# A change to a kernel

A Trainium2 kernel in raw Bass. Each change is traced through the code before it is run; then its result is given, and at the end why.

## The inputs

The reference program's inputs, by name, type and shape:

~~~text
x: float32 [16, 128, 128]
ctx_1024: float32 [16, 128, 128]
fside_BxS2_0: float32 [16, 128]
itok_BxS2_0_7: int32 [16, 128]
mask_BxS2_bf0: bool [16, 128]
L0_attn_w_qkv: float32 [128, 384]
L0_attn_w_out: float32 [128, 128]
L0_xattn_Wq: float32 [128, 128]
L0_xattn_Wk_b: float32 [8, 128, 128]
L0_xattn_Wv_b: float32 [8, 128, 128]
L0_xattn_Wo: float32 [128, 128]
L0_xattn_bo: float32 [128]
L0_ffn_in_proj_w: float32 [384, 128]
L0_ffn_in_proj_b: float32 [384]
L0_ffn_out_proj_w: float32 [128, 128]
L0_ffn_out_proj_b: float32 [128]
L0_ffn_ln1_g: float32 [128]
L0_ffn_ln1_b: float32 [128]
L0_ffn_ln2_g: float32 [128]
L0_ffn_ln2_b: float32 [128]
L0_ffn_wg: float32 [128, 8]
L0_ffn_w1: float32 [8, 128, 512]
L0_ffn_b1: float32 [8, 512]
L0_ffn_w2: float32 [8, 512, 128]
L0_ffn_b2: float32 [8, 128]
~~~

## The kernel

This version passes the check below. Parts that the changes do not touch are left out, as marked.

~~~python
import numpy as np
import concourse.bass as bass
from concourse import mybir
from contextlib import ExitStack
B, S, D = 16, 128, 128
H, HD = 16, 8
NBUCKET = 8
MH, MHD = 4, 32
# ... lines 9 to 21 stand in the diff
    T = 2 * B
    nloads = [0]
    NPOS = S // B
    st = ExitStack()
    with st:
        def sb(name, shape, dt=f32):
            return st.enter_context(nc.sbuf_tensor(name, shape, dt))
        def sem(name):
            return st.enter_context(nc.semaphore(name))
        w_qkv_sb = sb("w_qkv_sb", [128, 3 * D])
        w_out_sb = sb("w_out_sb", [128, 2, D])
        wq_sb = sb("wq_sb", [128, D])
        wkv_sb = sb("wkv_sb", [128, NBUCKET, 2 * D])
        bo_row = sb("bo_row", [1, D])
        ones_row = sb("ones_row", [1, 128])
        inw_sb = sb("inw_sb", [128, 3 * D])
        inb_col = sb("inb_col", [128, 3])
        ow_sb = sb("ow_sb", [128, D])
        ob_row = sb("ob_row", [1, D])
        ln_rows = sb("ln_rows", [128, 4, D])
        wg_sb = sb("wg_sb", [128, E])
        w1t_sb = sb("w1t_sb", [128, E, FC, D])
        w2_sb = sb("w2_sb", [128, E, FC, D])
# ... lines 45 to 52 stand in the diff
        batchof = sb("batchof", [128, B])
        x_sb = sb("x_sb", [128, B, D])
        ctx_sb = sb("ctx_sb", [128, B, S])
        itok_i = sb("itok_i", [128, B, S], mybir.dt.int32)
        itok_bf = sb("itok_bf", [128, B, S], bf16)
        onehot = sb("onehot", [128, NBUCKET, B, S], bf16)
        tk = sb("tk", [128, B, S])
# ... lines 60 to 65 stand in the diff
        minus_half = sb("minus_half", [128, 1])
# ... lines 67 to 73 stand in the diff
        k4 = sb("k4", [128, 2, QUADS, S], f32r)
        vaug = sb("vaug", [128, 2, H, 32])
        p_sb = sb("p_sb", [128, 2, QUADS, QUADS, S])
        m_sb = sb("m_sb", [128, 2, QUADS, QUADS])
        pT = sb("pT", [128, 2, QUADS, QUADS, S])
        oT = sb("oT", [128, QUADS, S])
        rden = sb("rden", [128, QUADS, QUADS])
        o_sb = sb("o_sb", [128, D])
        ofT = sb("ofT", [128, S])
        free = onehot[:, :, :, :].rearrange("p e b s -> p (e b s)").bitcast(f32)
        spans = [free[:, i * B * S:(i + 1) * B * S].rearrange("p (b s) -> p b s", b=B) for i in range(4)]
        y0T, qT, kT, aT = spans
        y0 = itok_i[:, :, :].bitcast(f32)
        y1 = tk[:, :, :]
        y1T = pad_big[:, :, :]
# ... lines 89 to 95 stand in the diff
        crep = sb("crep", [128, D])
        st16 = sb("st16", [128, B, 6])
        mv16 = sb("mv16", [128, B, 2])
# ... lines 99 to 133 stand in the diff
        assert len(names) == len(set(names))
        s = {n: sem(n) for n in names}
        block = st.enter_context(nc.Block())
        def late(k, n=0):
            return not isinstance(k, int) or n <= k < T
        def layer_of(k, layer):
            return layer if not isinstance(k, int) else int(k >= B)
        def batch(k, layer):
            return k - B if layer_of(k, layer) else k
# ... lines 143 to 163 stand in the diff
            sp.dma_start(ctx_sb[:, :, :], ctxT.rearrange("b d s -> d b s")).then_inc(s["ctx_in"], 16)
            sp.dma_start(tk[:, :, :], fside.partition_broadcast(128)).then_inc(s["ctx_in"], 16)
            sp.dma_start(tq[:, :], fsideT).then_inc(s["ctx_in"], 16)
            sp.dma_start(wq_sb[:, :], wq).then_inc(s["xw_in"], 16)
# ... lines 168 to 184 left out
        def _(dve):
            dve.memset(ones_row[:, :], 1.0).then_inc(s["ones_ready"], 1)
            dve.memset(vaug[:, :, :, :], 1.0).then_inc(s["ones_ready"], 1)
# ... lines 188 to 194 stand in the diff
                if isinstance(t, int):
                    dve.wait_ge(s["bn_step"], 2 * t + 1)
                    if t >= 1:
                        dve.wait_ge(s["xn_ready"], t)
# ... lines 199 to 202 left out
                dve.tensor_scalar(veps[:, :], mv[:, 1:2], EPS, None, ALU.add).then_inc(s["veps_ready"], 1)
            def norm_rows(t, layer):
                dve.wait_ge(s["pow_done"], t + 1)
                if late(t, 1):
# ... lines 207 to 216 stand in the diff
                dve.tensor_copy(ks[:, :, 0, :, :].bitcast(f32r), k).then_inc(s["hi_done"], 1)
                dve.wait_ge(s["hi_done"], 2 * h + 1)
# ... lines 219 to 236 stand in the diff
                dve.reciprocal(rden[:, :, :], o4[:, :, :, HD]).then_inc(s["den_done"], 1)
                dve.wait_ge(s["den_done"], o + 1)
                if late(o, 1):
                    dve.wait_ge(s["fT_done"], o)
                dve.tensor_tensor(o_sb[:, :].rearrange("p (r j c) -> p r j c", r=QUADS, j=QUADS),
                                  o4[:, :, :, 0:HD],
                                  rden[:, :, :].unsqueeze(3).broadcast_to([128, QUADS, QUADS, HD]),
                                  ALU.mult).then_inc(s["o_ready"], 1)
# ... lines 245 to 287 stand in the diff
            dve.tensor_copy(crepT[:, :, :], cT[:, :].unsqueeze(1).broadcast_to([128, B, E])).then_inc(s["crepT_ready"], 1)
            dve.wait_ge(s["resid_done"], T)
            with dve.Fori(0, B) as b:
                dve.bn_stats(st16[:, b, :], x_sb[:, b, :]).then_inc(s["st_step"], 1)
# ... lines 292 to 305 left out
            def mha_sum(n):
                dve.wait_ge(s["f_exped"], n + 1)
                dve.tensor_reduce(dsum[:, n, :], p_sb[:, (n // 4) % 2, n % 4, :, :], AX.X, ALU.add).then_inc(s["f_sum"], 1)
                dve.wait_ge(s["f_sum"], n + 1)
                dve.reciprocal(drec[:, n, :], dsum[:, n, :]).then_inc(s["f_drec"], 1)
            def variances(i, k):
                for u in range(2):
                    dve.bn_aggr(mv2[:, u, :], st2[:, u, :]).then_inc(s["mv_step"], 1)
# ... lines 314 to 327 stand in the diff
            with dve.Fori(0, B // 2) as i:
                for u in range(2):
                    b = 2 * i + u
                    dve.wait_ge(s["f_proj_done"], b + 1)
# ... lines 332 to 398 left out
        def _(pool):
            pool.wait_ge(s["ones_ready"], 5)
            def mask_part(part):
                if part == 0:
                    pool.wait_ge(s["ctx_in"], 16 * 5)
                    ins = pool.tensor_tensor(tk[:, :, :], tk[:, :, :],
                                             tq[:, :].unsqueeze(2).broadcast_to([128, B, S]), ALU.subtract)
# ... lines 406 to 451 stand in the diff
            def mha_divide(n):
                p_unit = p_sb[:, (n // 4) % 2, n % 4, :, :]
                pool.wait_ge(s["f_drec"], n + 1)
# ... lines 455 to 468 stand in the diff
                    pool.tensor_tensor(rs2[:, u:u + 1], ve2[:, u:u + 1], minus_half[:, :], ALU.pow).then_inc(s["pow_done"], 1)
            pool.wait_ge(s["crep_copied"], 1)
            pool.wait_ge(s["ffn_w_in"], 16 * nloads[0])
            pool.wait_ge(s["f_pT_done"], 4 * MH)
# ... lines 473 to 477 left out
            with pool.Fori(0, B // 2) as i:
# ... lines 479 to 489 left out
                for u in range(2):
                    pool.wait_ge(s["veps_ready"], T + B + 2 * i + u + 1)
                    pool.tensor_tensor(rs2[:, u:u + 1], ve2[:, u:u + 1], minus_half[:, :], ALU.pow).then_inc(s["pow_done"], 1)
        @block.scalar
# ... lines 494 to 555 stand in the diff
                act.copy(mexp[:, 4 * i:4 * i + 4, :], quad[2 + i]).then_inc(s["m_copied"], 1)
            act.wait_ge(s["crep_done"], 1)
            act.copy(crep[:, :], bank[4][:, 0:128]).then_inc(s["crep_copied"], 1)
            act.wait_ge(s["cm_ready"], B)
# ... lines 560 to 570 left out
            def mha_pT_copy(n):
# ... lines 572 to 575 left out
                if n % 4 == 3:
                    i = n // 4
                    act.wait_ge(s["f_pv_done"], i + 1)
                    act.activation(aT[:, :, 4 * NPOS * i:4 * NPOS * (i + 1)].rearrange("p b (r j) -> p r b j", r=QUADS),
# ... lines 580 to 588 stand in the diff
                mha_pT_copy(n)
            with act.Fori(0, B // 2) as i:
                for u in range(2):
# ... lines 592 to 594 left out
            act.wait_ge(s["route_step"], 3)
            act.activation(lg[:, :, :], r_a[:, :, :], ACT.Exp).then_inc(s["gexp_ready"], 1)
            act.wait_ge(s["gkT_done"], 1)
# ... lines 598 to 615 stand in the diff
                if late(p, 1) or j >= 2:
                    pe.wait_ge(s["pT_copied"], 4 * p + j - 1)
                for r in range(QUADS):
                    mm = pe.transpose(bank[4 + j % 2][:, r * S:(r + 1) * S], p_sb[:, u, j, r, :], ident[:, :])
# ... lines 620 to 646 stand in the diff
                        pe.wait_ge(s["split_done"], 2 * h)
# ... lines 648 to 675 stand in the diff
                    for r in range(QUADS):
                        mm = pe.transpose(quad[1][:, r, :], ks[:, 4 * r:4 * r + 4, :, :, :]
                                          .rearrange("p j b a d -> p (j b a d)"), ident[:, :])
# ... lines 679 to 691 stand in the diff
                    if late(p, 1):
                        pe.wait_ge(s["oT_copied"], p)
                    for r in range(QUADS):
                        for j in range(QUADS):
# ... lines 696 to 709 stand in the diff
                                   start=(c == 0), stop=(c == FC - 1))
                if e % 4 == 3:
                    mm.then_inc(s["m_done"], 1)
            pe.wait_ge(s["pT_copied"], 4 * T)
            for e in range(E):
                for c in range(FC):
                    mm = pe.matmul(bank[4][:, e:e + 1], w2_sb[:, e, c, :], b1t_sb[:, c, e:e + 1],
# ... lines 717 to 721 left out
            for b in range(B):
                pe.wait_ge(s["y0_ready"], b + 1)
                if b % 4 == 0 and b >= 8:
                    pe.wait_ge(s["f_xT_copied"], b // 4 - 1)
                mm = pe.transpose(quad[(b // 4) % 2][:, b % 4, :], y0[:, b, :], ident[:, :])
                if b % 4 == 3:
                    mm.then_inc(s["f_xT_done"], 1)
# ... lines 729 to 734 stand in the diff
                    pe.wait_ge(s["kT_ready"], i - 1)
                for a in range(2):
                    pe.matmul(bank[2 * (i % 2) + a], inw_sb[:, a * D:(a + 1) * D], y0T[:, 4 * i:4 * i + 4, :],
                              start=True, stop=True).then_inc(s["qk_done"], 1)
                for g in range(4 * i, 4 * i + 4):
                    mm = pe.matmul(quad[4 + i][:, g % 4, :], y0T[:, g, :], inw_sb[:, 2 * D:3 * D], start=True, stop=True)
# ... lines 741 to 744 left out
            def mha_pT_unit(n):
# ... lines 746 to 748 left out
                for r in range(QUADS):
                    mm = pe.transpose(quad[4 + n % 2][:, r, :], p_sb[:, (n // 4) % 2, n % 4, r, :], ident[:, :])
                mm.then_inc(s["f_pT_done"], 1)
                if n % 4 == 3:
# ... lines 753 to 756 left out
                    for r in range(QUADS):
                        for j in range(MH):
                            mm = pe.matmul(quad[6][32 * j:32 * j + 32, r, :], vM[:, 4 * i + r, MHD * j:MHD * (j + 1)],
                                           pT[:, i % 2, j, r, :], start=True, stop=True, skip_group_check=True)
                    mm.then_inc(s["f_pv_done"], 1)
# ... lines 762 to 771 stand in the diff
            for n in range(4 * MH - 4, 4 * MH):
                mha_pT_unit(n)
            pe.wait_ge(s["aT_ready"], 4)
# ... lines 775 to 797 left out
            for b in range(B):
# ... lines 799 to 801 left out
                for a in range(2):
                    mm = pe.matmul(bank[2 * u + a], y1T[:, b, :], mexp[:, 4 * a:4 * a + 4, :], start=True, stop=True)
# ... lines 804 to 810 left out
def kernel(**inputs):
# ... lines 812 to 817 left out
    bf = ml_dtypes.bfloat16
    p = _np.arange(128)
    arrays = {
# ... lines 821 to 841 left out
        "w1t": a["L0_ffn_w1"].transpose(0, 2, 1),
        "b1t": a["L0_ffn_b1"].T,
# ... lines 844 to 851 stand in the diff
    }
    arrays = {k: _np.ascontiguousarray(v) for k, v in arrays.items()}
# ... lines 854 to 860 left out
~~~

## The check

Each version is built for the chip and then run in the instruction-level simulator with its race detector on. The run must end, and the outputs must be finite and agree with the reference within bounds. A version can fail by a data race, a semaphore race, a deadlock, NaN or inf, wrong values, a read of memory that it has not written, or a refusal by the build. The simulator fills memory that was never written with NaN and refuses most reads of bytes that still belong to an earlier tile.

## Change 1, to the kernel above

~~~diff
--- before.py
+++ after.py
@@ -9,13 +9,13 @@
 E, FF = 8, 512
 CAP = B * S // E
 EPS = 1e-5
-NEG = -float(2 ** 100)
+MASKED = float(2 ** 100)
 QUADS = 4
-LAGS = 5
+LAGS = 4
 PEEL = 6
 def decoder_kernel(nc, x, ctxT, fside, fsideT, itok, pad, w_qkv, w_out, wq, wkv, wo, bo,
                    inw, inb, ow, ob, g1, be1, g2, be2, wg, w1t, b1t, w2, b2t,
-                   c_ident, c_causal, c_samepos, c_before, c_rank, c_batchof, out):
+                   c_ident, c_ident_bf, c_causal, c_samepos, c_before, c_rank, c_batchof, out):
     f32, f32r, bf16 = mybir.dt.float32, mybir.dt.float32r, mybir.dt.bfloat16
     ALU, ACT, AX = mybir.AluOpType, mybir.ActivationFunctionType, mybir.AxisListType
     FC = FF // 128
@@ -45,8 +45,9 @@
         b1t_sb = sb("b1t_sb", [128, FC, E])
         b2t_sb = sb("b2t_sb", [128, E])
         ident = sb("ident", [128, 128])
-        causal = sb("causal", [128, 128])
-        samepos = sb("samepos", [128, 128])
+        causal = sb("causal", [128, 128], bf16)
+        ident_bf = sb("ident_bf", [128, 128], bf16)
+        samepos = sb("samepos", [128, 128], bf16)
         before = sb("before", [128, 128], bf16)
         ones_bf = sb("ones_bf", [128, 128], bf16)
         rank = sb("rank", [128, B, E])
@@ -60,6 +61,8 @@
         tq = sb("tq", [128, B])
         pad_words = sb("pad_words", [128, B, S // 4], mybir.dt.int32)
         pad_big = sb("pad_big", [128, B, S])
+        xmask = pad_big[:, :, :].rearrange("p b s -> p (b s)").bitcast(bf16)[:, 0:B * S]\
+            .rearrange("p (b s) -> p b s", b=B)
         stats = sb("stats", [128, 6])
         mv = sb("mv", [128, 2])
         veps = sb("veps", [128, 1])
@@ -67,7 +70,8 @@
         rstd = sb("rstd", [128, 1])
         xn = sb("xn", [128, D])
         xnT = sb("xnT", [128, S])
-        cm = sb("cm", [128, 2, NBUCKET, S])
+        cm = sb("cm", [128, NBUCKET, S])
+        kv_sb = sb("kv_sb", [128, B, 2, D])
         qs = sb("qs", [128, H, 2, 2, HD])
         ks = sb("ks", [128, H, 2, 2, HD])
         q4 = sb("q4", [128, 2, QUADS, S], f32r)
@@ -89,7 +93,7 @@
         vM = ctx_sb[:, :, :]
         prod = pT[:, :, :, :, :].rearrange("p u j r q -> p u (j r q)")[:, :, 0:E * D]\
             .rearrange("p u (e d) -> p u e d", e=E)
-        mexp = sb("mexp", [128, E, D])
+        mexp = cm[:, :, :]
         cT = sb("cT", [128, E])
         cblk = p_sb[:, 0, :, :, :].rearrange("p j r k -> p (j r) k")
         crepT = sb("crepT", [128, B, E])
@@ -99,35 +103,36 @@
         ve16 = sb("ve16", [128, B])
         half16 = sb("half16", [128, B])
         rs16 = sb("rs16", [128, B])
-        dsum = sb("dsum", [128, 4 * MH, QUADS])
-        drec = sb("drec", [128, 4 * MH, QUADS])
-        lg = sb("lg", [128, B, E])
-        r_a = sb("r_a", [128, B, E])
-        r_b = sb("r_b", [128, B, E])
-        r_m = sb("r_m", [128, B])
-        r_s = sb("r_s", [128, B])
-        pick = sb("pick", [128, B, E])
-        cum = sb("cum", [128, B + 1, E])
+        spare = kv_sb[:, :, :, :].rearrange("p b a d -> p (b a d)")
+        used = [0]
+        def over_kv(n, *dims):
+            used[0] += n
+            part = spare[:, used[0] - n:used[0]]
+            return part.rearrange("p (a b) -> p a b", b=dims[0]) if dims else part
+        dsum = over_kv(4 * MH * QUADS, QUADS)
+        drec = over_kv(4 * MH * QUADS, QUADS)
+        lg, r_a, r_b = (over_kv(B * E, E) for _ in range(3))
+        r_m, r_s = over_kv(B), over_kv(B)
+        pick = over_kv(B * E, E)
+        cum = over_kv((B + 1) * E, E)
+        gk = over_kv(B * E, E)
+        gkT = over_kv(128)
         pick_bf = sb("pick_bf", [128, B, E], bf16)
         cum_bf = sb("cum_bf", [128, B, E], bf16)
-        gk = sb("gk", [128, B, E])
-        gkT = sb("gkT", [128, 128])
         st2 = sb("st2", [128, 2, 6])
         mv2 = sb("mv2", [128, 2, 2])
         ve2 = sb("ve2", [128, 2])
         rs2 = sb("rs2", [128, 2])
-        z = sb("z", [128, 2, D])
-        w = sb("w", [128, 2, D])
+        z, w = over_kv(2 * D, D), over_kv(2 * D, D)
         ps = st.enter_context(nc.psum_tensor("ps", [128, 8, 512], f32))
         bank = [ps[:, i, :] for i in range(8)]
         quad = [b.rearrange("p (r k) -> p r k", r=QUADS) for b in bank]
-        names = """consts_in x_in attn_w_in ctx_in xw_in ffn_w_in ones_ready bn_step veps_ready pow_done xn_ready
+        names = """consts_in x_in x_rest_in wqkv_in attn_w_in ctx_in xw_in ffn_w_in ones_ready bn_step veps_ready pow_done xn_ready
             xT_done xnT_copied qkv_done hi_done split_done v_copied q4T_done q4_copied k4T_done k4_copied
-            s_done added maxed subbed exped pT_done pT_copied pv_done oT_copied o4_done den_done o_ready
-            fT_done fT_copied proj_done resid_done onehot_step mask_step cm_ready stored
+            s_done least_ready exped wq_ready w_ffq_ready pT_done pT_copied pv_done oT_copied o4_done den_done o_ready
+            fT_done fT_copied proj_done resid_done onehot_step mask_step cm_ready kv_done kv_copied stored
             m_done m_copied cT_done cT_ready crepT_ready crep_done crep_copied st_step mv_step ve_ready rs_ready
-            y0_ready f_xT_done f_xT_copied qk_done qT_ready kT_ready v_done v_ready f_s_done f_added f_maxed
-            f_subbed f_exped f_sum f_drec f_divided f_pT_done f_pT_copied f_pv_done aT_ready f_proj_done
+            y0_ready f_xT_done f_xT_copied qk_done qT_ready kT_ready v_done v_ready f_s_done f_least_ready f_exped f_sum f_drec f_divided f_pT_done f_pT_copied f_pv_done aT_ready f_proj_done
             z_ready w_ready wg_step y1_ready y1T_done y1T_copied logits_done route_step shifted gexp_ready
             cum_ready place_done gk_ready gkT_done gkT_copied cblk_ready xb_ready ffn_done bias_done gated
             tree_step tree_done y2_stats y2_w out_rows""".split()
@@ -143,21 +148,22 @@
         def pipeline(e, step):
             for layer in range(2):
                 for t in range(layer * B, layer * B + PEEL):
-                    step(t, t % 2, layer)
+                    step(t, t % 2, layer, t // 2)
                 with e.Fori((layer * B + PEEL) // 2, (layer + 1) * B // 2) as i:
-                    step(2 * i, 0, layer)
-                    step(2 * i + 1, 1, layer)
+                    step(2 * i, 0, layer, i)
+                    step(2 * i + 1, 1, layer, i)
             for t in range(T, T + LAGS):
-                step(t, t % 2, 1)
+                step(t, t % 2, 1, t // 2)
         def bcast(v):
-            return v[:, :].unsqueeze(2).broadcast_to([128, B, E])
+            return v.unsqueeze(2).broadcast_to([128, B, E])
         @block.sync
         def _(sp):
             sp.dma_start(x_sb[:, 0:4, :], x[0:4].rearrange("b s d -> s b d")).then_inc(s["x_in"], 16)
             sp.dma_start(ident[:, :], c_ident).then_inc(s["consts_in"], 16)
-            sp.dma_start(w_qkv_sb[:, :], w_qkv).then_inc(s["attn_w_in"], 16)
+            sp.dma_start(w_qkv_sb[:, :], w_qkv).then_inc(s["wqkv_in"], 16)
             sp.dma_start(causal[:, :], c_causal).then_inc(s["consts_in"], 16)
-            sp.dma_start(x_sb[:, 4:B, :], x[4:B].rearrange("b s d -> s b d")).then_inc(s["x_in"], 16)
+            sp.dma_start(ident_bf[:, :], c_ident_bf).then_inc(s["consts_in"], 16)
+            sp.dma_start(x_sb[:, 4:B, :], x[4:B].rearrange("b s d -> s b d")).then_inc(s["x_rest_in"], 16)
             sp.dma_start(w_out_sb[:, 0, :], w_out).then_inc(s["attn_w_in"], 16)
             sp.dma_start(itok_i[:, :, :], itok.partition_broadcast(128)).then_inc(s["ctx_in"], 16)
             sp.dma_start(pad_words[:, :, :], pad.partition_broadcast(128)).then_inc(s["ctx_in"], 16)
@@ -188,7 +194,10 @@
             dve.memset(minus_half[:, :], -0.5).then_inc(s["ones_ready"], 1)
             dve.memset(half16[:, :], -0.5).then_inc(s["ones_ready"], 1)
             dve.memset(ones_bf[:, :], 1.0).then_inc(s["ones_ready"], 1)
-            dve.wait_ge(s["x_in"], 32)
+            dve.wait_ge(s["wqkv_in"], 16)
+            dve.tensor_scalar(w_qkv_sb[:, 0:D], w_qkv_sb[:, 0:D], -HD ** -0.5, None, ALU.mult)\
+               .then_inc(s["wq_ready"], 1)
+            dve.wait_ge(s["x_in"], 16)
             def norm_stats(t, layer):
                 dve.bn_stats(stats[:, :], x_sb[:, batch(t, layer), :]).then_inc(s["bn_step"], 1)
             def norm_variance(t):
@@ -207,10 +216,14 @@
                     dve.wait_ge(s["xT_done"], t)
                 dve.tensor_scalar(xn[:, :], x_sb[:, batch(t, layer), :], mv[:, 0:1], rstd[:, :],
                                   ALU.subtract, ALU.mult).then_inc(s["xn_ready"], 1)
-            def split(h):
+            def split(h, layer):
                 dve.wait_ge(s["qkv_done"], h + 1)
-                heads = bank[0][:, 0:2 * D].rearrange("p (a h d) -> p a h d", a=2, d=HD)
-                q, k = (heads[:, i, :, :].unsqueeze(2).broadcast_to([128, H, 2, HD]) for i in range(2))
+                q, k = bank[0][:, 0:D], bank[0][:, D:2 * D]
+                if layer_of(h, layer):
+                    dve.wait_ge(s["kv_copied"], 2 * (h - B) + 1)
+                    k = kv_sb[:, h - B, 0, :]
+                q, k = (a.rearrange("p (h d) -> p h d", d=HD).unsqueeze(2).broadcast_to([128, H, 2, HD])
+                        for a in (q, k))
                 if late(h, 1):
                     dve.wait_ge(s["k4T_done"], h)
                 dve.tensor_copy(qs[:, :, :, 0, :].bitcast(f32r), q).then_inc(s["hi_done"], 1)
@@ -219,18 +232,16 @@
                 dve.tensor_tensor(qs[:, :, :, 1, :], q, qs[:, :, :, 0, :], ALU.subtract).then_inc(s["split_done"], 1)
                 dve.wait_ge(s["hi_done"], 2 * h + 2)
                 dve.tensor_tensor(ks[:, :, 1, :, :], k, ks[:, :, 0, :, :], ALU.subtract).then_inc(s["split_done"], 1)
-            def unit(c, j, u, layer):
-                mask = tk[:, batch(c, layer), :] if layer_of(c, layer) else causal[:, :]
-                if isinstance(c, int) and c == B and j == 0:
-                    dve.wait_ge(s["mask_step"], 4)
+            def unit(c, j, u):
+                dve.wait_ge(s["s_done"], 4 * c + j + 1)
                 if j == 0 and late(c, 2):
-                    dve.wait_ge(s["pT_done"], 4 * c - 4)
-                dve.wait_ge(s["s_done"], 4 * c + j + 1)
-                dve.tensor_tensor(p_sb[:, u, j, :, :], quad[2 + j % 2],
-                                  mask.unsqueeze(1).broadcast_to([128, QUADS, S]), ALU.add)\
-                   .then_inc(s["added"], 1)
-                dve.wait_ge(s["added"], 4 * c + j + 1)
-                dve.tensor_reduce(m_sb[:, u, j, :], p_sb[:, u, j, :, :], AX.X, ALU.max).then_inc(s["maxed"], 1)
+                    dve.wait_ge(s["exped"], 4 * c - 4)
+                dve.tensor_reduce(m_sb[:, u, j, :], quad[2 + j % 2], AX.X, ALU.min).then_inc(s["least_ready"], 1)
+            def k4_copy(h, u):
+                dve.wait_ge(s["k4T_done"], h + 1)
+                if late(h, 2):
+                    dve.wait_ge(s["s_done"], 4 * h - 4)
+                dve.tensor_copy(k4[:, u, :, :], quad[1]).then_inc(s["k4_copied"], 1)
             def divide(o):
                 dve.wait_ge(s["o4_done"], o + 1)
                 o4 = bank[7].rearrange("p (r j c) -> p r j c", r=QUADS, j=QUADS)
@@ -245,43 +256,50 @@
             def residual(f, layer):
                 dve.wait_ge(s["proj_done"], f + 1)
                 rows = x_sb[:, batch(f, layer), :]
-                dve.tensor_tensor(rows, rows, bank[1][:, 128:256], ALU.add).then_inc(s["resid_done"], 1)
-            def buckets(e0, e1):
-                for e in range(e0, e1):
-                    dve.tensor_scalar(onehot[:, e, :, :], itok_bf[:, :, :], float(e), None, ALU.is_equal)\
-                       .then_inc(s["onehot_step"], 1)
-            def step(t, u, layer):
-                h, c, o, f = t - 1, t - 2, t - 4, t - 5
+                dve.tensor_tensor(rows, rows, bank[7][:, D:2 * D], ALU.add).then_inc(s["resid_done"], 1)
+            def step(t, u, layer, pair):
+                h, c, o = t - 1, t - 2, t - 4
+                if isinstance(t, int) and t == 4:
+                    dve.wait_ge(s["x_rest_in"], 16)
+                if isinstance(t, int) and t == B:
+                    dve.wait_ge(s["xw_in"], 64)
+                    dve.tensor_scalar(wq_sb[:, :], wq_sb[:, :], -HD ** -0.5, None, ALU.mult)\
+                       .then_inc(s["wq_ready"], 1)
                 if late(t):
                     norm_stats(t, layer)
                 if late(c):
-                    unit(c, 0, u, layer)
+                    unit(c, 0, u)
+                if late(o):
+                    divide(o)
                 if late(t):
                     norm_variance(t)
-                if late(h):
-                    split(h)
-                if late(c):
-                    unit(c, 1, u, layer)
-                if late(f):
-                    residual(f, layer)
+                if late(c):
+                    unit(c, 1, u)
+                if late(h):
+                    split(h, layer)
                 if late(t):
                     norm_rows(t, layer)
                 if late(c):
-                    unit(c, 2, u, layer)
+                    unit(c, 2, u)
+                if late(h):
+                    k4_copy(h, 1 - u)
+                if late(c):
+                    unit(c, 3, u)
                 if late(o):
-                    divide(o)
-                if late(c):
-                    unit(c, 3, u, layer)
-                if isinstance(t, int) and t == 2:
+                    residual(o, layer)
+                if isinstance(t, int) and t == 0:
                     dve.wait_ge(s["ctx_in"], 16 * 5)
                     dve.tensor_copy(itok_bf[:, :, :], itok_i[:, :, :]).then_inc(s["onehot_step"], 1)
-                    dve.tensor_scalar(pad_big[:, :, :], pad_words[:, :, :].bitcast(mybir.dt.uint8), -NEG, None, ALU.mult)\
-                       .then_inc(s["onehot_step"], 1)
+                    dve.tensor_scalar(pad_big[:, :, :], pad_words[:, :, :].bitcast(mybir.dt.uint8), -MASKED, None,
+                                      ALU.mult).then_inc(s["onehot_step"], 1)
                     dve.wait_ge(s["onehot_step"], 1)
-                if isinstance(t, int) and t in (3, 4):
-                    buckets(4 * (t - 3), 4 * (t - 2))
+                    for e in range(NBUCKET):
+                        dve.tensor_scalar(onehot[:, e, :, :], itok_bf[:, :, :], float(e), None, ALU.is_equal)\
+                           .then_inc(s["onehot_step"], 1)
             pipeline(dve, step)
             dve.wait_ge(s["ffn_w_in"], 16 * nloads[0])
+            dve.tensor_scalar(inw_sb[:, 0:D], inw_sb[:, 0:D], -MHD ** -0.5, None, ALU.mult).then_inc(s["w_ffq_ready"], 1)
+            dve.tensor_scalar(inb_col[:, 0:1], inb_col[:, 0:1], -MHD ** -0.5, None, ALU.mult).then_inc(s["w_ffq_ready"], 1)
             dve.wait_ge(s["cT_done"], 1)
             dve.tensor_tensor(cT[:, :], bank[4][:, 0:E], b2t_sb[:, :], ALU.add).then_inc(s["cT_ready"], 1)
             dve.wait_ge(s["cT_ready"], 1)
@@ -314,14 +332,9 @@
                     dve.wait_ge(s["mv_step"], B * (k + 1) + 2 * i + u + 1)
                     dve.tensor_scalar(ve2[:, u:u + 1], mv2[:, u, 1:2], EPS, None, ALU.add).then_inc(s["veps_ready"], 1)
             for n in range(4 * MH):
-                scores = p_sb[:, (n // 4) % 2, n % 4, :, :]
-                if n >= 8:
-                    dve.wait_ge(s["f_pT_done"], n - 7)
                 dve.wait_ge(s["f_s_done"], n + 1)
-                dve.tensor_tensor(scores, quad[n % 4], samepos[:, :].unsqueeze(1).broadcast_to([128, QUADS, 128]), ALU.add)\
-                   .then_inc(s["f_added"], 1)
-                dve.wait_ge(s["f_added"], n + 1)
-                dve.tensor_reduce(m_sb[:, (n // 4) % 2, n % 4, :], scores, AX.X, ALU.max).then_inc(s["f_maxed"], 1)
+                dve.tensor_reduce(m_sb[:, (n // 4) % 2, n % 4, :], quad[n % 4], AX.X, ALU.min)\
+                   .then_inc(s["f_least_ready"], 1)
                 if n >= 1:
                     mha_sum(n - 1)
             mha_sum(4 * MH - 1)
@@ -406,46 +419,33 @@
                 else:
                     pool.wait_ge(s["mask_step"], part)
                 if part == 1:
-                    ins = pool.tensor_scalar(tk[:, :, :], tk[:, :, :], 0.0, -NEG, ALU.is_gt, ALU.mult)
+                    ins = pool.tensor_scalar(tk[:, :, :], tk[:, :, :], 0.0, -MASKED, ALU.is_gt, ALU.mult)
                 if part == 2:
                     pool.wait_ge(s["onehot_step"], 2)
                     ins = pool.tensor_tensor(tk[:, :, :], tk[:, :, :], pad_big[:, :, :], ALU.add)
                 if part == 3:
-                    ins = pool.tensor_scalar(tk[:, :, :], tk[:, :, :], -NEG, 0.0, ALU.subtract, ALU.min)
+                    ins = pool.tensor_scalar(xmask, tk[:, :, :], MASKED, 0.0, ALU.add, ALU.max)
                 ins.then_inc(s["mask_step"], 1)
-            def bucket_ctx(t, u):
-                b = t - B
-                if not isinstance(t, int) or t >= B + 2:
-                    pool.wait_ge(s["qkv_done"], t - 1)
-                if isinstance(t, int) and t == B:
-                    pool.wait_ge(s["onehot_step"], NBUCKET + 2)
-                pool.tensor_tensor(cm[:, u, :, :], onehot[:, :, b, :],
-                                   ctx_sb[:, b, :].unsqueeze(1).broadcast_to([128, NBUCKET, S]),
+            def bucket_ctx(pair):
+                if not isinstance(pair, int) or pair >= 1:
+                    pool.wait_ge(s["kv_done"], 2 * pair)
+                pool.tensor_tensor(cm[:, :, :], onehot[:, :, pair, :],
+                                   ctx_sb[:, pair, :].unsqueeze(1).broadcast_to([128, NBUCKET, S]),
                                    ALU.mult).then_inc(s["cm_ready"], 1)
-            def unit(c, j, u):
-                pool.wait_ge(s["maxed"], 4 * c + j + 1)
-                pool.tensor_tensor(p_sb[:, u, j, :, :], p_sb[:, u, j, :, :],
-                                   m_sb[:, u, j, :].unsqueeze(2).broadcast_to([128, QUADS, S]),
-                                   ALU.subtract).then_inc(s["subbed"], 1)
-            def step(t, u, layer):
-                c = t - 2
+            def step(t, u, layer, pair):
                 if late(t):
                     pool.wait_ge(s["veps_ready"], t + 1)
                     if late(t, 1):
                         pool.wait_ge(s["xn_ready"], t)
                     pool.tensor_tensor(rstd[:, :], veps[:, :], minus_half[:, :], ALU.pow)\
                         .then_inc(s["pow_done"], 1)
-                if late(c):
-                    unit(c, 0, u)
-                    unit(c, 1, u)
-                if late(t) and layer_of(t, layer):
-                    bucket_ctx(t, u)
-                if late(c):
-                    unit(c, 2, u)
                 if isinstance(t, int) and 2 <= t < 6:
                     mask_part(t - 2)
-                if late(c):
-                    unit(c, 3, u)
+                if u == 0 and late(t):
+                    if isinstance(t, int) and t == 0:
+                        pool.wait_ge(s["ctx_in"], 16 * 5)
+                        pool.wait_ge(s["onehot_step"], NBUCKET + 2)
+                    bucket_ctx(pair)
             pipeline(pool, step)
             pool.wait_ge(s["ve_ready"], 1)
             pool.tensor_tensor(rs16[:, :], ve16[:, :], half16[:, :], ALU.pow).then_inc(s["rs_ready"], 1)
@@ -455,14 +455,7 @@
                 pool.tensor_tensor(p_unit, p_unit, drec[:, n, :].unsqueeze(2).broadcast_to([128, QUADS, 128]), ALU.mult)\
                     .then_inc(s["f_divided"], 1)
             for n in range(4 * MH):
-                p_unit = p_sb[:, (n // 4) % 2, n % 4, :, :]
-                pool.wait_ge(s["f_maxed"], n + 1)
-                pool.tensor_tensor(p_unit, p_unit, m_sb[:, (n // 4) % 2, n % 4, :].unsqueeze(2)
-                                   .broadcast_to([128, QUADS, 128]), ALU.subtract).then_inc(s["f_subbed"], 1)
-                if n >= 2:
-                    mha_divide(n - 2)
-            mha_divide(4 * MH - 2)
-            mha_divide(4 * MH - 1)
+                mha_divide(n)
             with pool.Fori(0, B // 2) as i:
                 for u in range(2):
                     pool.wait_ge(s["veps_ready"], T + 2 * i + u + 1)
@@ -494,62 +487,69 @@
         def _(act):
             act.wait_ge(s["ones_ready"], 5)
             def exp_unit(c, j, u):
-                act.wait_ge(s["subbed"], 4 * c + j + 1)
-                act.activation(p_sb[:, u, j, :, :], p_sb[:, u, j, :, :], ACT.Exp, scale=HD ** -0.5)\
-                   .then_inc(s["exped"], 1)
+                act.wait_ge(s["least_ready"], 4 * c + j + 1)
+                for r in range(QUADS):
+                    ins = act.activation(p_sb[:, u, j, r, :], quad[2 + j % 2][:, r, :], ACT.Exp,
+                                         bias=m_sb[:, u, j, r:r + 1], scale=-1.0)
+                ins.then_inc(s["exped"], 1)
             def pT_copy(p, j, u):
                 act.wait_ge(s["pT_done"], 4 * p + j + 1)
                 if j == 0 and late(p, 2):
                     act.wait_ge(s["pv_done"], p - 1)
                 act.copy(pT[:, u, j, :, :], quad[4 + j % 2]).then_inc(s["pT_copied"], 1)
-            def v_copy(h, u):
+            def v_copy(h, u, layer):
                 act.wait_ge(s["qkv_done"], h + 1)
                 if late(h, 2):
                     act.wait_ge(s["pv_done"], h - 1)
-                act.copy(vaug[:, u, :, 0:HD], bank[0][:, 2 * D:3 * D].rearrange("p (h d) -> p h d", d=HD))\
-                   .then_inc(s["v_copied"], 1)
-            def quad_copy(h, name, dst):
-                act.wait_ge(s[name + "T_done"], h + 1)
-                if late(h, 2):
-                    act.wait_ge(s["s_done"], 4 * h - 4)
-                act.copy(dst, quad[1]).then_inc(s[name + "_copied"], 1)
-            def step(t, u, layer):
+                if layer_of(h, layer):
+                    act.wait_ge(s["kv_copied"], 2 * (h - B) + 2)
+                    v = kv_sb[:, h - B, 1, :]
+                else:
+                    v = bank[0][:, 2 * D:3 * D]
+                act.copy(vaug[:, u, :, 0:HD], v.rearrange("p (h d) -> p h d", d=HD)).then_inc(s["v_copied"], 1)
+            def step(t, u, layer, pair):
                 h, c, p, o = t - 1, t - 2, t - 3, t - 4
-                if late(c):
-                    v_copy(c, u)
+                if late(o):
+                    act.wait_ge(s["pv_done"], o + 1)
+                    if late(o, 1):
+                        act.wait_ge(s["o4_done"], o)
+                    act.copy(oT[:, :, :], quad[6]).then_inc(s["oT_copied"], 1)
                 if late(h):
                     act.wait_ge(s["xT_done"], h + 1)
                     if late(h, 1):
                         act.wait_ge(s["qkv_done"], h)
                     act.copy(xnT[:, :], bank[0][:, 384:512]).then_inc(s["xnT_copied"], 1)
+                if late(c):
+                    exp_unit(c, 0, u)
                 if late(p):
-                    exp_unit(p, 3, 1 - u)
                     pT_copy(p, 0, 1 - u)
-                    pT_copy(p, 1, 1 - u)
-                if late(c):
-                    exp_unit(c, 0, u)
-                if late(h):
-                    quad_copy(h, "q4", q4[:, 1 - u, :, :])
-                if late(p):
-                    pT_copy(p, 2, 1 - u)
-                if late(c):
-                    exp_unit(c, 1, u)
-                if late(h):
-                    quad_copy(h, "k4", k4[:, 1 - u, :, :])
-                if late(p):
-                    pT_copy(p, 3, 1 - u)
-                if late(c):
-                    exp_unit(c, 2, u)
-                if late(p):
-                    act.wait_ge(s["pv_done"], p + 1)
-                    if late(p, 1):
-                        act.wait_ge(s["o4_done"], p)
-                    act.copy(oT[:, :, :], quad[6]).then_inc(s["oT_copied"], 1)
+                if late(h):
+                    v_copy(h, 1 - u, layer)
                 if late(o):
                     act.wait_ge(s["fT_done"], o + 1)
                     if late(o, 1):
                         act.wait_ge(s["proj_done"], o)
                     act.copy(ofT[:, :], bank[1][:, 0:128]).then_inc(s["fT_copied"], 1)
+                if late(c):
+                    exp_unit(c, 1, u)
+                if late(p):
+                    pT_copy(p, 1, 1 - u)
+                if late(h):
+                    act.wait_ge(s["q4T_done"], h + 1)
+                    if late(h, 2):
+                        act.wait_ge(s["s_done"], 4 * h - 4)
+                    act.copy(q4[:, 1 - u, :, :], quad[1]).then_inc(s["q4_copied"], 1)
+                if late(p):
+                    pT_copy(p, 2, 1 - u)
+                if late(c):
+                    exp_unit(c, 2, u)
+                if late(p):
+                    pT_copy(p, 3, 1 - u)
+                if late(c):
+                    exp_unit(c, 3, u)
+                if late(h):
+                    act.wait_ge(s["kv_done"], h + 1)
+                    act.copy(kv_sb[:, pair - 1 + u, 1 - u, :], bank[7][:, 0:D]).then_inc(s["kv_copied"], 1)
             pipeline(act, step)
             for i in range(2):
                 act.wait_ge(s["m_done"], i + 1)
@@ -580,9 +580,11 @@
                                    quad[6].rearrange("p r (b j) -> p r b j", j=NPOS), ACT.Identity,
                                    bias=inb_col[:, 2:3]).then_inc(s["aT_ready"], 1)
             for n in range(4 * MH):
-                p_unit = p_sb[:, (n // 4) % 2, n % 4, :, :]
-                act.wait_ge(s["f_subbed"], n + 1)
-                act.activation(p_unit, p_unit, ACT.Exp, scale=MHD ** -0.5).then_inc(s["f_exped"], 1)
+                act.wait_ge(s["f_least_ready"], n + 1)
+                for r in range(QUADS):
+                    ins = act.activation(p_sb[:, (n // 4) % 2, n % 4, r, :], quad[n % 4][:, r, :], ACT.Exp,
+                                         bias=m_sb[:, (n // 4) % 2, n % 4, r:r + 1], scale=-1.0)
+                ins.then_inc(s["f_exped"], 1)
                 if n >= 4:
                     mha_pT_copy(n - 4)
             for n in range(4 * MH - 4, 4 * MH):
@@ -598,18 +600,24 @@
             act.copy(gkT[:, :], bank[4][:, 0:128]).then_inc(s["gkT_copied"], 1)
         @block.tensor
         def _(pe):
-            pe.wait_ge(s["consts_in"], 32)
+            pe.wait_ge(s["consts_in"], 48)
             pe.wait_ge(s["ones_ready"], 5)
-            pe.wait_ge(s["attn_w_in"], 32)
-            def s_unit(c, j, u):
+            pe.wait_ge(s["attn_w_in"], 16)
+            def s_unit(c, j, u, layer):
                 if j == 0:
+                    pe.wait_ge(s["q4_copied"], c + 1)
                     pe.wait_ge(s["k4_copied"], c + 1)
+                    if isinstance(c, int) and c == B:
+                        pe.wait_ge(s["mask_step"], 4)
                 if late(c, 1) or j >= 2:
-                    pe.wait_ge(s["added"], 4 * c + j - 1)
+                    pe.wait_ge(s["exped"], 4 * c + j - 1)
+                mask = xmask[:, batch(c, layer), :] if layer_of(c, layer) else causal[:, :]
+                pe.matmul(quad[2 + j % 2], ident_bf[:, :], mask.unsqueeze(1).broadcast_to([128, QUADS, S]),
+                          start=True, stop=False, skip_group_check=True)
                 rows = slice(32 * j, 32 * j + 32)
                 for r in range(QUADS):
-                    mm = pe.matmul(bank[2 + j % 2][:, r * S:(r + 1) * S], q4[rows, u, r, :], k4[rows, u, r, :],
-                                   start=True, stop=True)
+                    mm = pe.matmul(quad[2 + j % 2][:, r, :], q4[rows, u, r, :], k4[rows, u, r, :],
+                                   start=False, stop=True, skip_group_check=True)
                 mm.then_inc(s["s_done"], 1)
             def pT_unit(p, j, u):
                 pe.wait_ge(s["exped"], 4 * p + j + 1)
@@ -620,27 +628,28 @@
                 mm.then_inc(s["pT_done"], 1)
             def project(h, u, layer):
                 pe.wait_ge(s["xnT_copied"], h + 1)
+                if isinstance(h, int) and h % B == 0:
+                    pe.wait_ge(s["wq_ready"], h // B + 1)
                 if layer_of(h, layer) == 0:
                     pe.matmul(bank[0][:, 0:3 * D], xnT[:, :], w_qkv_sb[:, :], start=True, stop=True)\
                       .then_inc(s["qkv_done"], 1)
                 else:
-                    if isinstance(h, int) and h == B:
+                    pe.matmul(bank[0][:, 0:D], xnT[:, :], wq_sb[:, :], start=True, stop=True)\
+                      .then_inc(s["qkv_done"], 1)
+            def buckets_kv(h, u, pair, e0, e1):
+                if e0 == 0:
+                    if isinstance(h, int) and h == 0:
                         pe.wait_ge(s["xw_in"], 64)
-                    pe.matmul(bank[0][:, 0:D], xnT[:, :], wq_sb[:, :], start=True, stop=True)
-                    pe.wait_ge(s["cm_ready"], h - B + 1)
-                    for e in range(NBUCKET):
-                        mm = pe.matmul(bank[0][:, D:3 * D], cm[:, u, e, :], wkv_sb[:, e, :],
-                                       start=(e == 0), stop=(e == NBUCKET - 1))
-                    mm.then_inc(s["qkv_done"], 1)
-            def step(t, u, layer):
-                h, c, p, o, f = t - 1, t - 2, t - 3, t - 4, t - 5
-                if late(f):
-                    pe.wait_ge(s["fT_copied"], f + 1)
-                    lf = layer_of(f, layer)
-                    mm = pe.matmul(bank[1][:, 128:256], ofT[:, :], w_out_sb[:, lf, :], start=True, stop=(lf == 0))
-                    if lf:
-                        mm = pe.matmul(bank[1][:, 128:256], ones_row[:, :], bo_row[:, :], start=False, stop=True)
-                    mm.then_inc(s["proj_done"], 1)
+                    pe.wait_ge(s["cm_ready"], pair + u)
+                    if late(h, 3):
+                        pe.wait_ge(s["o_ready"], h - 2)
+                for e in range(e0, e1):
+                    mm = pe.matmul(bank[7][:, 0:D], cm[:, e, :], wkv_sb[:, e, (1 - u) * D:(2 - u) * D],
+                                   start=(e == 0), stop=(e == NBUCKET - 1))
+                if e1 == NBUCKET:
+                    mm.then_inc(s["kv_done"], 1)
+            def step(t, u, layer, pair):
+                h, c, p, o = t - 1, t - 2, t - 3, t - 4
                 if late(h):
                     pe.wait_ge(s["xn_ready"], h + 1)
                     if late(h, 1):
@@ -648,28 +657,44 @@
                         pe.wait_ge(s["v_copied"], h)
                     pe.transpose(bank[0][:, 384:512], xn[:, :], ident[:, :]).then_inc(s["xT_done"], 1)
                 if late(c):
-                    s_unit(c, 0, u)
-                    s_unit(c, 1, u)
+                    s_unit(c, 0, u, layer)
+                if late(o):
+                    pe.wait_ge(s["oT_copied"], o + 1)
+                    if late(o, 1):
+                        pe.wait_ge(s["resid_done"], o)
+                        pe.wait_ge(s["kv_copied"], min(h, T) if isinstance(h, int) else h)
+                    for r in range(QUADS):
+                        mm = pe.transpose(quad[7][:, r, :], oT[:, r, :], ident[:, :])
+                    mm.then_inc(s["o4_done"], 1)
                 if late(p):
                     pT_unit(p, 0, 1 - u)
                 if late(h):
                     project(h, 1 - u, layer)
+                if late(c):
+                    s_unit(c, 1, u, layer)
+                if late(o):
+                    pe.wait_ge(s["o_ready"], o + 1)
+                    if late(h, 1):
+                        pe.wait_ge(s["k4_copied"], h)
+                    pe.transpose(bank[1][:, 0:128], o_sb[:, :], ident[:, :]).then_inc(s["fT_done"], 1)
                 if late(p):
                     pT_unit(p, 1, 1 - u)
-                if late(c):
-                    s_unit(c, 2, u)
+                if late(h):
+                    buckets_kv(h, u, pair, 0, 4)
                 if late(h):
                     pe.wait_ge(s["split_done"], 2 * h + 1)
-                    if late(f):
-                        pe.wait_ge(s["resid_done"], f + 1)
+                    if late(o):
+                        pe.wait_ge(s["fT_copied"], o + 1)
+                    if late(h, 1):
+                        pe.wait_ge(s["k4_copied"], h)
                     for r in range(QUADS):
                         mm = pe.transpose(quad[1][:, r, :], qs[:, 4 * r:4 * r + 4, :, :, :]
                                           .rearrange("p j b a d -> p (j b a d)"), ident[:, :])
                     mm.then_inc(s["q4T_done"], 1)
+                if late(c):
+                    s_unit(c, 2, u, layer)
                 if late(p):
                     pT_unit(p, 2, 1 - u)
-                if late(c):
-                    s_unit(c, 3, u)
                 if late(h):
                     pe.wait_ge(s["split_done"], 2 * h + 2)
                     pe.wait_ge(s["q4_copied"], h + 1)
@@ -679,13 +704,17 @@
                     mm.then_inc(s["k4T_done"], 1)
                 if late(p):
                     pT_unit(p, 3, 1 - u)
+                if late(h):
+                    buckets_kv(h, u, pair, 4, NBUCKET)
+                if late(c):
+                    s_unit(c, 3, u, layer)
                 if late(o):
-                    pe.wait_ge(s["oT_copied"], o + 1)
-                    if late(o, 1):
-                        pe.wait_ge(s["o_ready"], o)
-                    for r in range(QUADS):
-                        mm = pe.transpose(quad[7][:, r, :], oT[:, r, :], ident[:, :])
-                    mm.then_inc(s["o4_done"], 1)
+                    pe.wait_ge(s["fT_copied"], o + 1)
+                    lo = layer_of(o, layer)
+                    mm = pe.matmul(bank[7][:, D:2 * D], ofT[:, :], w_out_sb[:, lo, :], start=True, stop=(lo == 0))
+                    if lo:
+                        mm = pe.matmul(bank[7][:, D:2 * D], ones_row[:, :], bo_row[:, :], start=False, stop=True)
+                    mm.then_inc(s["proj_done"], 1)
                 if late(p):
                     pe.wait_ge(s["pT_copied"], 4 * p + 4)
                     pe.wait_ge(s["v_copied"], p + 1)
@@ -696,14 +725,9 @@
                             mm = pe.matmul(quad[6][32 * j:32 * j + 32, r, :], vaug[:, 1 - u, 4 * r + j, :],
                                            pT[:, 1 - u, j, r, :], start=True, stop=True, skip_group_check=True)
                     mm.then_inc(s["pv_done"], 1)
-                if late(o):
-                    pe.wait_ge(s["o_ready"], o + 1)
-                    if late(h):
-                        pe.wait_ge(s["k4_copied"], h + 1)
-                    pe.transpose(bank[1][:, 0:128], o_sb[:, :], ident[:, :]).then_inc(s["fT_done"], 1)
             pipeline(pe, step)
             pe.wait_ge(s["ffn_w_in"], 16 * nloads[0])
-            pe.wait_ge(s["added"], 4 * T)
+            pe.wait_ge(s["exped"], 4 * T)
             for e in range(E):
                 for c in range(FC):
                     mm = pe.matmul(bank[2 + e // 4][:, (e % 4) * D:(e % 4 + 1) * D], w1t_sb[:, e, c, :], w2_sb[:, e, c, :],
@@ -729,6 +753,7 @@
             pe.wait_ge(s["f_xT_copied"], 4)
             pe.wait_ge(s["m_copied"], 2)
             pe.wait_ge(s["crep_copied"], 1)
+            pe.wait_ge(s["w_ffq_ready"], 2)
             for i in range(4):
                 if i >= 2:
                     pe.wait_ge(s["qT_ready"], i - 1)
@@ -762,10 +787,13 @@
             for n in range(4 * MH):
                 i, j = n // 4, n % 4
                 if n >= 4:
-                    pe.wait_ge(s["f_added"], n - 3)
+                    pe.wait_ge(s["f_exped"], n - 3)
                 rows = slice(MHD * j, MHD * (j + 1))
+                pe.matmul(quad[j], ident_bf[:, :], samepos[:, :].unsqueeze(1).broadcast_to([128, QUADS, 128]),
+                          start=True, stop=False, skip_group_check=True)
                 for r in range(QUADS):
-                    mm = pe.matmul(quad[j][:, r, :], qT[rows, 4 * i + r, :], kT[rows, 4 * i + r, :], start=True, stop=True)
+                    mm = pe.matmul(quad[j][:, r, :], qT[rows, 4 * i + r, :], kT[rows, 4 * i + r, :],
+                                   start=False, stop=True, skip_group_check=True)
                 mm.then_inc(s["f_s_done"], 1)
                 if n >= 4:
                     mha_pT_unit(n - 4)
@@ -844,8 +872,9 @@
         "w2": a["L0_ffn_w2"],
         "b2t": a["L0_ffn_b2"].T,
         "c_ident": _np.eye(128, dtype=_np.float32),
-        "c_causal": _np.where(p[:, None] >= p[None, :], 0.0, NEG).astype(_np.float32),
-        "c_samepos": _np.where(p[:, None] % 8 == p[None, :] % 8, 0.0, NEG).astype(_np.float32),
+        "c_ident_bf": _np.eye(128, dtype=bf),
+        "c_causal": _np.where(p[:, None] >= p[None, :], 0.0, MASKED).astype(bf),
+        "c_samepos": _np.where(p[:, None] % 8 == p[None, :] % 8, 0.0, MASKED).astype(bf),
         "c_before": (p[:, None] < p[None, :]).astype(bf),
         "c_rank": _np.broadcast_to(_np.arange(E, 0, -1, dtype=_np.float32), (128, B, E)),
         "c_batchof": (p[:, None] // E == _np.arange(B)[None, :]).astype(_np.float32),
~~~

### Trace

1. Hunks in order.
 - Constants: `MASKED`, `LAGS = 4`, new input `c_ident_bf`.
 - SBUF: `causal` and `samepos` become bf16; `ident_bf` is added; `xmask` overlays `pad_big`; `cm` becomes single; `kv_sb` [128,B,2,D] is added; `mexp` overlays `cm`; routing and norm scratch overlay `kv_sb`.
 - Semaphores: `x_rest_in`, `wqkv_in`, `least_ready`, `wq_ready`, `w_ffq_ready`, `kv_done`, `kv_copied`, `f_least_ready` are added.
 - `pipeline` passes `pair`. The sync DMAs are re-tagged.
 - DVE: scales q weights, reads k from `kv_sb` in layer 1, takes minima, copies k4, takes the residual from bank 7, builds one-hots at t=0.
 - Pool: mask signs, one `bucket_ctx` per pair, subtraction removed.
 - ACT: exp straight from PSUM, `v_copy(h)`, a kv copy at the step end.
 - PE: mask by matmul, `buckets_kv` in two halves, projection in bank 7.
 - FFN attention: the same mask and exp pattern. Host arrays follow.

2. Space. `kv_sb` adds 16384 bytes per partition. The declarations, all printed, add up as follows: weights 49708; small constants with `ident_bf` 2464; inputs and one-hots 80000; norm buffers 1068; `cm` through `ofT` 72896; the remainder 2352. The total is 208488 bytes. The usable space is about 208 KiB, so about 4,300 bytes remain. Small alignment roundings fit. The overlay uses 64+64+384+32+128+136+128+128+256+256 = 1576 of 4096 elements.

3. Does the mask keep its meaning? `tk` becomes 0 or -M, and `pad_big` is 0 or -M. Part 3 gives `max(sum + M, 0)`: M where neither term is set, 0 where one or both are. Scores carry a negated scale, the minimum is the bias, and `scale=-1.0` gives exp(min - score). A masked entry gives exp of about -2^100, or 0. The bf16 value 2^100 is exact. `xmask` takes 4096 bytes of the 8192 in `pad_big`; part 3 reads `tk` only and follows part 2's `mask_step`. PE waits `mask_step` 4 at c=16. The signs are consistent.

4. Is the mask matmul followed by four score matmuls a sound accumulation? The first has `start=True` over all 512 columns, setting the bits; the four with `start=False` add. The Trainium skill's PSUM page states that a matmul without `first_mm` adds where the bit is set. Each bank is reused after `exped >= 4c+j-1`: at c=1, j=0 the threshold is 3, unit (0,2), the last user of bank 2. ACT runs after DVE's minimum there, so both readers are done.

5. Bank 7 holds o4, kv columns 0:128 and projection columns 128:256. The kv group is split into e=0..3 and e=4..7; the PE code between them touches banks 1 to 5 only, so no start clears its bits. Before the kv group at h≥3, `o_ready >= h-2` equals o+1, so the divide has finished. For h=1, the previous kv copy on ACT precedes the `xnT_copied` 2 that `project(1)` awaits, and ACT is strict FIFO by the skill's PSUM page. Projection may write columns 128:256 while ACT still reads columns 0:128 for `kv_copied`; no semaphore orders the two. The skill's PSUM page counts that as a bank collision if they coincide. In each step ACT reaches that copy only after `exp_unit(c, 3)`, which needs a DVE minimum after the scores, whereas PE issues the projection right after the scores. That is an open possible fault.

6. Pool and `cm`. `bucket_ctx(pair)` runs at even t and waits `kv_done >= 2*pair`. At t=2 it waits 2, supplied by PE's h=0 (t=1) and h=1 (t=2). PE's step 2 needs `pow_done` 3 through DVE, and Pool issued that before `bucket_ctx`. PE waits `cm_ready >= pair + u`: t=1 gives 0+1=1, t=2 gives 1+0=1, t=32 gives 16, the total available. No cycle arises here.

7. Which kv half is made when? PE's `(1 - u) * D` selects K at odd t (u=1) and V at even t (u=0). ACT stores to `kv_sb[:, pair - 1 + u, 1 - u, :]`. Therefore t=1 stores batch 0 K, t=2 batch 0 V, t=31 batch 15 K, t=32 batch 15 V. Each copy has `wait_ge(s["kv_done"], h + 1)` and increments `kv_copied`, so after ACT's step t the count is t for t up to 32.

8. Do layer-1 readers find their half? DVE's `split(h)` waits `2 * (h - B) + 1`. At h=16, t=17 the threshold is 1; at h=31, t=32 it is 31, reached at the end of ACT's step 31. K is available every time.
 ACT's `v_copy(h)` waits `2 * (h - B) + 2`. At h=16, t=17: 2 against 16 copied. A middle trip, h=24, t=25: 18 against 24. At h=30, t=31: 30 against 30, just enough. At h=31, t=32: 32 against 31.

9. Can another increment supply the 32nd? The only printed increment of `kv_copied` is ACT's `act.copy(kv_sb[:, pair - 1 + u, 1 - u, :], bank[7][:, 0:D])`, at the end of `step`. In step 32 the order on ACT is `oT` copy, `xnT` copy, `exp_unit(c, 0)`, `pT_copy(p, 0)`, then `v_copy(h, 1 - u, layer)`, and only after exp 3 the kv copy. `late(31)` holds since T=32, and `layer_of(31, 1)` is 1, so the wait is emitted. Copies from steps 1 to 31 sum to 31. ACT therefore waits for an increment that stands behind the wait in its own queue. Finishing `kv_done` on PE would not help.

10. Does the run get as far as t=32? In step 1, PE performs xT, project, half kv, q4T, k4T and the other half; DVE performs split, norm rows, k4 copy; ACT performs `xnT`, v, q4 and kv copies. Their thresholds match those producers. In step 4, o4 waits `oT_copied` 1, which ACT issues first in its step 4 after `pv_done` 1 from PE's step 3; `fT` then needs DVE's divide, issued before `split`. In the steady state the o4 wait `kv_copied >= h` is met by ACT's previous step. At t=33 the `min(h, T)` caps the threshold at 32. Nothing printed blocks earlier.

11. Remaining places. `wq_ready` reaches 1 at the start and 2 at t=16, before `project(16)`. `x_rest_in` is awaited at t=4. `mexp` over `cm` is written after `m_done`, behind all kv matmuls on PE. FFN attention waits `f_exped >= n-3` before bank reuse.

12. Weighing: the bank 7 overlap in step 5 is merely possible. The ACT self-wait at t=32 follows from counts on every schedule: threshold 32 against 31, the missing increment behind it. The forecast is a run that stops in the last part of the attention pipeline with ACT blocked and the other engines waiting for it.

Verdict before the run: it deadlocks (chance of passing: 3 in 100).

### Result

The version failed with a data race.

~~~text
PsumBankConflict: PSUM bank conflict (core 0): DVE READ(ps) and the earlier Activation READ(ps) both use PSUM bank 0, partitions 0-31, and nothing orders them: the earlier instruction is Activation instruction #2 and engine DVE is only synchronized with Activation instructions through #1.
Prior Instruction I-1550 : ACT TensorCopy wait:S[qkv_done]>=1 out=[dt.float32@vaug_set:[[1024, 128], [32, 16], [1, 8]]] in=[dt.float32@ps_set+256:[[4096, 128], [1, 128]]]  update:S[v_copied]++1
Current Instruction I-125 : DVE TensorCopy wait:S[qkv_done]>=1 out=[dt.float32r@qs_set:[[512, 128], [16, 32], [1, 8]]] in=[dt.float32@ps_set:[[4096, 128], [8, 16], [0, 2], [1, 8]]]  update:S[hi_done]++1
~~~

## Trying a fix

For h=0, DVE's first copy in `split` reads bank 0 columns 0:128 and ACT's `v_copy` reads columns 256:384. Both wait only `qkv_done` 1, so neither is ordered. The change set this off by calling `v_copy(h, 1 - u, layer)` before ACT has any evidence that `split(h)` ended. That place also deadlocks: from h=2 it needs `pv_done` h-1, behind `pT_copy(p, 3)`, and at h=31 the 32nd `kv_copied`. Calling it after the kv copy cures all three: `kv_done` h+1 follows `k4T`, which awaited `split_done` 2h+2. A wait added in place would leave the deadlocks. The same slip stands at bank 7: PE's projection and DVE's residual are unordered with ACT's kv copy, so the projection must await `kv_copied` h+1.

~~~diff
--- before.py
+++ after.py
@@ -524,6 +524,4 @@
                 if late(p):
                     pT_copy(p, 0, 1 - u)
-                if late(h):
-                    v_copy(h, 1 - u, layer)
                 if late(o):
                     act.wait_ge(s["fT_done"], o + 1)
@@ -551,4 +549,5 @@
                     act.wait_ge(s["kv_done"], h + 1)
                     act.copy(kv_sb[:, pair - 1 + u, 1 - u, :], bank[7][:, 0:D]).then_inc(s["kv_copied"], 1)
+                    v_copy(h, 1 - u, layer)
             pipeline(act, step)
             for i in range(2):
@@ -711,4 +710,6 @@
                 if late(o):
                     pe.wait_ge(s["fT_copied"], o + 1)
+                    if late(h):
+                        pe.wait_ge(s["kv_copied"], h + 1)
                     lo = layer_of(o, layer)
                     mm = pe.matmul(bank[7][:, D:2 * D], ofT[:, :], w_out_sb[:, lo, :], start=True, stop=(lo == 0))
~~~

`v_copy(h)` now follows all reads of `split(h)`, and its `pv_done` wait follows the four `pT` copies. The kv copy precedes it, so the projection's new wait is met before `pv(p)` is needed; at t=32 the count is 32. PE's next `xT` awaits `v_copied` from the previous ACT step, so no cycle appears. No space is added. The remaining risk is a hidden bank conflict or a left-out wait in the feed-forward part; a pass is likely. Chance of passing: 80 in 100.

The patched version passed the check.

The run confirms that the three edits together remove the reported race and finish, though the patched version was not run on a chip. Neither deadlock was seen in a run, and the `kv_copied` wait before the projection was not tested alone. The patch cures the fault. It gives up two overlaps between engines: `v_copy(h)` with DVE's `split(h)`, and PE's projection with ACT's kv copy.

## Why change 1 failed

The Trainium skill's PSUM page gives the rule: two engines may not access one bank and quadrant together, reads against reads included, even at disjoint columns. In the passing kernel `v_copy(c, u)` ran a step later, behind ACT's k4 copy, whose `k4T_done` wait carried the end of `split`. Overlapping reads on a chip raise the error and mostly return wrong data, so a chip would be harmed where they coincide.

The trace in hindsight. Step 10 went wrong twice. It accepted the first trip because "Their thresholds match those producers". Matching thresholds do not order two consumers, and no step paired the readers of bank 0. The identical `qkv_done` waits, and the k4 copy removed from ACT, showed the conflict.

"Nothing printed blocks earlier" is also false. At t=3, h=2 and p=0, `v_copy` awaits `pv_done` 1, while PE's pv awaits `pT_copied` 4 and ACT has made one such copy, the other three standing behind the wait. Steps 8 and 9 count 32 against 31 correctly, but the self-wait could not have been reached. Step 12 therefore placed its deadlock far too late, and ranked it first without checking layer 0 for races.

Step 5's unordered bank 7 accesses recount as a real fault, though no run reported them, and `residual` beside ACT's kv copy belongs with them. Step 6 overstated one dependence: PE's step 2 does not need `pow_done` 3, since its waits on DVE are met before `norm_rows` of t=2. Its finding of no cycle is unaffected.

To carry over. When a PSUM copy is moved earlier on its queue, or a neighbouring copy leaves that queue, list every access that another engine makes to the same bank and quadrants, reads and writes alike, and find what orders each pair, reads against reads included. Two accesses released by the same semaphore value are the plainest sign that nothing does. Then recount each wait of the moved copy against what still stands behind it on its own queue.
